# A change to a kernel

A Trainium2 kernel in raw Bass. Each change is traced through the code before it is run; then its result is given, and at the end why.

## The inputs

From the reference program:

~~~python
kernel_name = 'mk_adj_preln_d4_adj_r2_d4a346'
~~~

The reference program's inputs, by name, type and shape:

~~~text
x: float32 [4096, 128]
adj: float32 [4096, 4096]
L0_gnn_weight: float32 [128, 128]
L0_gnn_bias: float32 [128]
L1_gnn_weight: float32 [256, 128]
L2_gnn_W: float32 [128, 128]
L3_gnn_W1: float32 [128, 128]
L3_gnn_b1: float32 [128]
L3_gnn_W2: float32 [128, 128]
L3_gnn_b2: float32 [128]
~~~

## The kernel

This version passes the check below. Parts that the changes do not touch are left out, as marked.

~~~python
import numpy as np
import concourse.bass as bass
from concourse import mybir
from contextlib import ExitStack
F32, BF16, F8, I32, U32 = (mybir.dt.float32, mybir.dt.bfloat16, mybir.dt.float8e4, mybir.dt.int32,
                           mybir.dt.uint32)
ALU = mybir.AluOpType
ACT = mybir.ActivationFunctionType
AX = mybir.AxisListType.X
ts, ds = bass.ts, bass.ds
P = 128
G = 4
# ... lines 13 to 15 left out
MIN_DENOMINATOR = 1e-10
DISTANCE_EPS = 1e-10
# ... lines 18 to 23 stand in the diff
def program(nc, x, adj, w0, b0, w1, w2, w31, b31, w32, b32, out):
    N, F = x.shape
    NT = N // P
    NG = NT // G
    FE = F + 1
    FW = 3 * FE
    BPB = 512 // P
    ctx = ExitStack()
    with ctx:
        def sb(name, shape, dt):
            return ctx.enter_context(nc.sbuf_tensor(name, shape, dt))
        def sem(name):
            return ctx.enter_context(nc.semaphore(name))
        adjT_dram = nc.dram_tensor("adjT_panels", (NT, P, NT * P // 2), BF16).ap()
        feat_dram = nc.dram_tensor("pool_features", (N + 1, F), F32).ap()
        g2_dram = nc.dram_tensor("last_features", (N, F), F32).ap()
        X = sb("X", [P, NT, F], F32)
        spare = sb("partsA", [P, NT * FW], BF16)
        partsA = spare[:, :].rearrange("p (t w) -> p t w", t=NT)
        partsB = sb("partsB", [P, NT, FW], BF16)
        side = sb("side", [P, NT, F], F32)
        rows = sb("rows", [P, 2, N], F32)
        panel = sb("panel", [P, G, NT, P], F8)
# ... lines 47 to 49 left out
        gath = sb("gath", [P, 2, LIST + 8, F], F32)
        gsc = sb("gsc", [P, G, FE], F32)
        rem = sb("rem", [P, G, FE], F32)
        agg = sb("agg", [P, G, FE], F32)
        xg = sb("xg", [P, G, F], F32)
# ... lines 55 to 61 stand in the diff
        rstd = sb("rstd", [P, G], F32)
        W = {k: sb(k, [P, F], F32) for k in ("W0", "W1a", "W1b", "W2", "W31", "W32")}
        B = {k: sb(k, [P, F], F32) for k in ("b0", "b31", "b32")}
        ident = sb("ident", [P, P], F32)
# ... lines 66 to 69 left out
        block_code = sb("block_code", [P, NT, 7], BF16)
        eps_ln = sb("eps_ln", [P, 1], F32)
        eps_dist = sb("eps_dist", [P, 1], F32)
        ones_col = sb("ones_col", [P, 1], F32)
# ... lines 74 to 91 stand in the diff
        general_mask, general_cap = hT[:, 0:64], hT[:, 64:128]
        general_new, general_acc = hn[:, 0, :], hn[:, 1, :]
# ... lines 94 to 97 left out
        sqg = sb("sqg", [P, G], F32)
        sqh = sb("sqh", [P, G], F32)
# ... lines 100 to 113 stand in the diff
        SDEG = sb("SDEG", [P, NT], F32)
        SSTD = sb("SSTD", [P, NT], F32)
        D2INV = sb("D2INV", [P, NT], F32)
        sg = sb("sg", [P, G, TOP], F32)
        bank = [ctx.enter_context(nc.psum_tensor(f"bank{i}", [P, 512], F32)) for i in range(8)]
        psT, psW, psV = bank[6], bank[7], bank[5]
        sq_junk = bank[4][:, :].rearrange("p (q f) -> p q f", q=G)
        s_loaded = sem("inputs_loaded")
        s_const = sem("constants_ready")
# ... lines 123 to 132 left out
        s_gsc = sem("operand_ready")
# ... lines 134 to 142 left out
        s_code_used = sem("codes_used")
        s_list = sem("list_chain")
        s_prod = sem("product_in_psum")
        s_agg = sem("product_taken")
        s_lprod = sem("layer_product_in_psum")
        s_sum = sem("layer_product_taken")
# ... lines 149 to 155 stand in the diff
        s_gen_used = sem("general_chunk_used")
        s_gen = sem("general_chain")
        s_load = [sem(f"panel_loaded{i}") for i in range(G)]
        s_tri = sem("first_codes_in_psum")
        s_first = sem("first_chunk_ready")
        s_fp = sem("first_features_in_psum")
# ... lines 162 to 168 stand in the diff
        s_ssh = sem("h_squares_ready")
        s_nn = sem("norms_ready")
# ... lines 171 to 194 left out
        waited = {k: sem(f"{k}_has_waited") for k in ("pe", "act", "dve", "pool")}
        block = ctx.enter_context(nc.Block())
        class Count:
            def __init__(self, base):
                self.base, self.k = base, 0
            def up(self):
                self.k += 1
                return self.base + self.k
# ... lines 203 to 206 left out
        def grp(t, g):
            return t[:, ds(g * G, G)]
        def turns(eng, body, first=0):
            body(first, True)
            with eng.Fori(first + 1, NG) as g:
                body(g, False)
        @block.sync
        def _(sp):
# ... lines 215 to 217 left out
            sp.dma_start(X[:, :, :], x.rearrange("(t p) f -> p t f", p=P)).then_inc(s_loaded, 16)
            for t, a in loads:
                sp.dma_start(t[:, :], a).then_inc(s_loaded, 16)
            for k, a in (("b0", b0), ("b31", b31), ("b32", b32)):
                sp.dma_start(B[k][:, :], a.partition_broadcast(P)).then_inc(s_loaded, 16)
            sp.wait_ge(s_const, 1)
            sp.dma_start(feat_dram[N:N + 1, :], zero_row[:, :]).then_inc(s_loaded, 16)
            def load_rows(g, q, peeled):
                t = g * G + q
                if not (peeled and q < 2):
                    sp.wait_ge(s_tr, 4 * (t - 1))
                sp.dma_start(rows[:, q % 2, :], adj[ts(t, P), :]).then_inc(s_rows[q % 2], 16)
            def store_panel(g, q):
                t = g * G + q
                sp.wait_ge(s_panel, 4 * (t + 1) + 2)
                sp.dma_start(adjT_dram[ds(t, 1), :, :].rearrange("a p n -> p (a n)"),
                             panel[:, q, :, :].rearrange("p b i -> p (b i)").bitcast(BF16)).then_inc(s_stored[q], 16)
            def turn(g, peeled):
                for q in range(G):
                    load_rows(g, q, peeled)
                    if not (peeled and q == 0):
                        if q:
                            store_panel(g, q - 1)
                        else:
                            store_panel(g - 1, G - 1)
            turns(sp, turn)
            store_panel(NG - 1, G - 1)
            for q in range(G):
# ... lines 246 to 252 stand in the diff
                        m = t * (N // 64) + c
                        sp.wait_ge(s_gen_used, m + 1)
                        sp.dma_start(general_mask[:, :], adj[ts(t, P), ts(c, 64)]).then_inc(s_gen_m, 16)
                        sp.dma_start(rows[:, :, :].rearrange("p a n -> p (a n)"),
                                     feat_dram[ts(c, 64), :].rearrange("j f -> (j f)").partition_broadcast(P)
                                     ).then_inc(s_gen_f, 16)
            def load_panel(g, q):
                sp.dma_start(panel[:, q, :, :].rearrange("p b i -> p (b i)").bitcast(BF16),
                             adjT_dram[ds(g * G + q, 1), :, :].rearrange("a p n -> p (a n)")
                             ).then_inc(s_load[q], 16)
            def turn(g, peeled):
                for q in range(G):
                    if not peeled:
                        sp.wait_ge(s_tri, 8 * (g * G + q - G + 1))
                    load_panel(g, q)
            turns(sp, turn)
            for ps in range(1, 5):
                def turn(g, peeled):
                    for q in range(G):
                        if peeled and ps == 1:
                            sp.wait_ge(s_tri, 8 * (NT - G + q + 1))
                        else:
                            sp.wait_ge(s_lprod, (g + (ps - 1) * NG) * G + q - G + 1)
                        load_panel(g, q)
                turns(sp, turn)
# ... lines 278 to 284 stand in the diff
                pe.wait_ge(s_norm, n + 1)
                for q in range(G):
                    i = pe.transpose(psT[:, q * P:(q + 1) * P], hn[:, q, :], ident[:, :])
                i.then_inc(s_hTp, 1)
                pe.wait_ge(s_hT, n + 1)
                pe.wait_ge(s_gsc, m + 1)
                ws = {0: ["W0"], 1: ["W1b", "W1a"], 2: ["W2"], 3: ["W31", "W32"]}[s]
                for w, o in zip(ws, (psW, psV)):
# ... lines 293 to 298 left out
            turns(pe, lambda g, peeled: aux(0, g))
# ... lines 300 to 309 left out
            def product_chunk(g, q, c, wait_parts):
# ... lines 311 to 313 left out
                if c == 0:
                    pe.wait_ge(s_agg, t + 1)
                pe.wait_ge(s_panel, 4 * t + c // 2 + 3)
                pe.wait_ge(s_code_used, 8 * t + c + 1)
                pe.sem_inc(waited["pe"], 1)
                for b in range(BPB):
                    j = c * BPB + b
                    i = pe.matmul(bank[q % 2][:, 0:FW], panel[:, q, j, :], parts_of[0][:, j, :],
                                  start=(j == 0), stop=(j == NT - 1))
# ... lines 323 to 329 stand in the diff
                for q in range(G):
                    before = (g, q - 1) if q else (g - 1, G - 1)
                    for c in range(NT // BPB):
                        if c % 2 == 0:
                            transposes(g, q, c // 2)
                        if not (peeled and q == 0):
                            product_chunk(*before, c, peeled and q == 1)
# ... lines 337 to 344 stand in the diff
                t = g * G + q
                pe.wait_ge(s_load[q], 16 * (g + 1))
                def tri_chunk(c):
                    pe.wait_ge(s_first, 8 * t + c + 1)
                    pe.sem_inc(waited["pe"], 1)
                    i = pe.matmul(bank[2 + c % 2][:, :], tri[:, :],
                                  panel[:, q, c * BPB:(c + 1) * BPB, :].rearrange("p b i -> p (b i)"),
# ... lines 352 to 355 left out
                for c in range(NT // BPB):
                    pe.wait_ge(s_first, 8 * t + c + 3)
                    pe.wait_ge(s_fp_used, 8 * t + c + 1)
                    pe.sem_inc(waited["pe"], 1)
                    for b in range(BPB):
# ... lines 361 to 375 left out
            def product(u, g, q, ps, first_group):
                T = (g + (ps - 1) * NG) * G + q
                pe.wait_ge(s_load[q], 16 * (g + ps * NG + 1))
                pe.wait_ge(s_sum, T + 1)
                pe.sem_inc(waited["pe"], 1)
# ... lines 381 to 386 left out
            def layer(u, ps, s):
                def turn(g, peeled):
                    for q in range(G):
                        product(u, g, q, ps, peeled)
                    if not peeled and s is not None:
                        aux(s, g - 1)
# ... lines 393 to 395 left out
            pe.wait_ge(s_fp_used, 8 * NT + 2)
# ... lines 397 to 423 left out
            pe.wait_ge(s_sum, 3 * NT + 4)
            def keys(g, peeled):
                for q in range(G):
                    t = g * G + q
                    pe.wait_ge(s_zs, t + 1)
                    for c in range(8):
                        pe.wait_ge(s_keyrow, 8 * t + c + 1)
                        o = bank[c]
# ... lines 432 to 434 left out
            with pe.Fori(0, NG) as g:
                keys(g, False)
            pe.wait_ge(s_keyrow, 8 * NT + 8)
# ... lines 438 to 444 stand in the diff
                n = g + s * NG
                act.wait_ge(s_mv, n + 1)
                act.activation(std[:, :], mv[:, :, 1], ACT.Sqrt, bias=eps_ln[:, 0:1]).then_inc(s_std, 1)
            def hT_of(s, g):
                act.wait_ge(s_hTp, g + s * NG + 1)
                act.activation(hT[:, :], psT[:, :], ACT.Relu).then_inc(s_hT, 1)
            def side_of(s, g):
                act.wait_ge(s_hw, g + s * NG + 1)
                act.copy(grp(side, g), psV[:, :].rearrange("p (q f) -> p q f", q=G)).then_inc(s_side, 1)
            def split(u, g):
                m = g + u * NG
                act.wait_ge(s_gsc, m + 2)
                act.copy(part(u, g, 0), gsc[:, :, :]).then_inc(s_p0, 1)
                act.wait_ge(s_rem, m + 2)
                act.copy(part(u, g, 1), rem[:, :, :]).then_inc(s_p1, 1)
            def turn(g, peeled):
                std_of(0, g)
                hT_of(0, g)
                if not peeled:
                    split(0, g - 1)
            turns(act, turn)
            split(0, NG - 1)
            def evac_panel(g, q, first_group):
# ... lines 468 to 471 left out
                for c in range(4):
                    act.wait_ge(s_tr, 4 * t + c + 1)
                    act.sem_inc(waited["act"], 1)
# ... lines 475 to 481 left out
            def turn(g, peeled):
                for q in range(G):
                    evac_panel(g, q, peeled)
                    if q == 2 and not peeled:
                        feat_store(g - 1)
                        split(1, g - 1)
# ... lines 488 to 492 left out
            def firsts(g, q):
                t = g * G + q
                for c in range(8):
                    act.wait_ge(s_tri, 8 * t + c + 1)
                    act.sem_inc(waited["act"], 1)
                    act.activation(first[:, q % 2, c * BPB:(c + 1) * BPB, :].rearrange("p b i -> p (b i)"),
                                   bank[2 + c % 2][:, :], ACT.Relu, saturate=False).then_inc(s_first, 1)
# ... lines 500 to 506 left out
            def turn(g, peeled):
                for q in range(G):
                    firsts(g, q)
                if not peeled:
                    after(2, 1, g - 1)
                std_of(1, g)
# ... lines 513 to 527 left out
            def turn(g, peeled):
                if not peeled:
                    after(3, 2, g - 1, ball_in)
                std_of(2, g)
# ... lines 532 to 540 left out
            def turn(g, peeled):
                if not peeled:
                    after(4, 3, g - 1)
                ball_out(g)
                std_of(3, g)
            turns(act, turn)
            after(4, 3, NG - 1)
            with act.Fori(0, NG) as g:
                act.wait_ge(s_zTp, g + 1)
                act.copy(zT[:, ds(g * G * P, G * P)], psT[:, :]).then_inc(s_zT, 1)
                act.wait_ge(s_sqTp, g + 1)
                act.copy(SQT[:, ds(g * G * P, G * P)], psW[0:3, :].bitcast(BF16)[:, 0:G * P]).then_inc(s_sqT, 1)
            act.wait_ge(s_zT, NG)
            def turn(g, peeled):
                for q in range(G):
                    t = g * G + q
                    if not (peeled and q < 2):
                        act.wait_ge(s_key, 8 * (t - 1))
                    act.copy(zs[:, q % 2, :], zT[:, ts(t, P)]).then_inc(s_zs, 1)
                    act.wait_ge(s_keyused, t + 1)
                    for c in range(8):
                        act.wait_ge(s_key, 8 * t + c + 1)
                        act.copy(rows[:, q % 2, c * 512:(c + 1) * 512], bank[c][:, :]).then_inc(s_keyrow, 1)
# ... lines 564 to 570 left out
            with act.Fori(0, NG) as g:
                act.wait_ge(s_gsc, g + 5 * NG + 2)
# ... lines 573 to 576 left out
            with act.Fori(0, NG // 2) as h:
                for r in range(2):
                    g = h * 2 + r
                    act.wait_ge(s_fin, g + 1)
                    act.dma_start(out[ds(g * G * P, G * P), :].rearrange("(t p) f -> p t f", p=P),
# ... lines 582 to 585 left out
        def _(pool):
            pool.memset(zero_row[:, :], 0.0).then_inc(s_const, 1)
            pool.memset(ident[:, :], 0.0).then_inc(s_const, 1)
            pool.wait_ge(s_const, 2)
            pool.affine_select(out=ident[:, :], in_=ident[:, :], compare_op=ALU.not_equal, fill=1.0, base=0,
                               pattern=[[-1, P]], channel_multiplier=1).then_inc(s_const, 1)
            pool.iota(code_row[:, :], pattern=[[-1, P]], base=P, channel_multiplier=0,
# ... lines 593 to 598 stand in the diff
            pool.memset(ones3[:, :], 1.0)
            pool.memset(gsc[:, :, F:FE], 1.0)
            pool.memset(wide[:, :, :], 0.0).then_inc(s_const, 1)
            pool.wait_ge(s_const, 4)
            pool.tensor_copy(identb[:, :], ident[:, :]).then_inc(s_const, 1)
            pool.tensor_tensor(diag_code[:, :], ident[:, :], code_row[:, :], ALU.mult).then_inc(s_const, 1)
# ... lines 605 to 610 stand in the diff
                pool.tensor_tensor(rem[:, :, :], gsc[:, :, :], part(u, g, 0), ALU.subtract).then_inc(s_rem, 1)
# ... lines 612 to 624 stand in the diff
                pool.tensor_copy(idx_now[:, q % 2, :], IDX[:, ds(t, 1), :].rearrange("p a k -> p (a k)")
# ... lines 626 to 635 stand in the diff
                if not peeled:
                    split(2, g - 1)
            turns(pool, turn)
            split(2, NG - 1)
            for u in (3, 4):
                with pool.Fori(0, NG) as g:
                    split(u, g)
            with pool.Fori(0, NG) as g:
                split(5, g)
            pool.wait_ge(s_g2, 16 * NG)
            def last_gathers(g, q):
                t = NT + g * G + q
                pool.wait_ge(s_gath_used, t + 1)
                pool.tensor_copy(idx_now[:, q % 2, 0:TOP], TI[:, ds(g * G + q, 1), :].rearrange("p a k -> p (a k)")
                                 ).then_inc(s_idx, 1)
                pool.wait_ge(s_idx, t + 1)
                pool.sem_inc(waited["pool"], 1)
# ... lines 653 to 670 stand in the diff
                return B[k][:, :].unsqueeze(1).to_broadcast([P, G, F])
            def normalise(s, g):
# ... lines 673 to 678 left out
                dve.sem_inc(waited["dve"], 1)
# ... lines 680 to 691 left out
            def operand(s, g):
# ... lines 693 to 696 left out
                if s == 3:
                    dve.tensor_tensor(gsc[:, :, 0:F], ps, per_row(grp(DINV, g)), ALU.mult).then_inc(s_gsc, 1)
                else:
                    dve.tensor_copy(gsc[:, :, 0:F], ps).then_inc(s_gsc, 1)
            def turn(g, peeled):
                if not peeled:
                    dve.wait_ge(s_norm, g)
                    dve.wait_ge(s_hTp, g)
                dve.tensor_copy(xg[:, :, :], grp(X, g)).then_inc(s_x, 1)
                normalise(0, g)
                if not peeled:
                    operand(0, g - 1)
            turns(dve, turn)
            operand(0, NG - 1)
            def take_product(T, q):
# ... lines 712 to 733 stand in the diff
                dve.sem_inc(waited["dve"], 1)
                dve.max(listed[:, q, 0:8], rest[:, :]).then_inc(s_list, 1)
                dve.wait_ge(s_list, c.up())
                dve.scalar_tensor_tensor(rest2[:, :], rest[:, :], listed[:, q, 7:8], rest[:, :],
                                         ALU.is_lt, ALU.mult).then_inc(s_list, 1)
# ... lines 739 to 757 stand in the diff
                gsc_free(1, g)
                if isinstance(g, int) and g == 0:
# ... lines 760 to 762 left out
                dve.tensor_tensor(tmp[:, :, :], agg[:, :, 0:F], bias3("b0"), ALU.add).then_inc(s_post, 1)
                dve.wait_ge(s_post, 2 * g + 1)
                dve.wait_ge(s_y, g + 1)
                dve.tensor_scalar(gsc[:, :, 0:F], tmp[:, :, :], 0.0, None, ALU.max).then_inc(s_post, 1)
# ... lines 767 to 778 stand in the diff
            dve.tensor_reduce(missing_n[:, :], missing[:, :], axis=AX, op=ALU.add).then_inc(s_deg, 1)
# ... lines 780 to 788 stand in the diff
                with dve.Fori(0, NT) as t:
                    dve.memset(general_acc[:, :], 0.0).then_inc(s_gen, 1)
                    with dve.Fori(0, CH) as c:
# ... lines 792 to 799 left out
                        dve.tensor_tensor(feats, feats, general_cap[:, :].unsqueeze(2).to_broadcast([P, 64, F]),
                                          ALU.min).then_inc(s_gen, 1)
                        dve.wait_ge(s_gen, k + 2)
                        dve.tensor_reduce(general_new[:, :], feats.rearrange("p j f -> p f j"), axis=AX,
# ... lines 804 to 808 left out
                        dve.sem_inc(s_gen_used, 1)
                    dve.tensor_copy(wide[:, ds(t, 1), :].rearrange("p a f -> p (a f)"), general_acc[:, :]
# ... lines 811 to 814 left out
            def pooled(g, q):
                t = g * G + q
                for c in range(8):
                    dve.wait_ge(s_fp, 8 * t + c + 1)
                    dve.tensor_reduce(gath[:, q % 2, LIST + c, :],
# ... lines 820 to 828 stand in the diff
                if not peeled:
                    operand(1, g - 1)
                c = Count(2 * NG + g * 3)
                dve.wait_ge(s_gath_used, (g + 1) * G + 2)
                dve.tensor_tensor(tmp[:, :, :], tmp[:, :, :], grp(wide, g), ALU.max).then_inc(s_post, 1)
                dve.wait_ge(s_post, c.up())
                dve.tensor_tensor(tmp[:, :, :], tmp[:, :, :], per_row(grp(NOROW, g)), ALU.add).then_inc(s_post, 1)
                dve.wait_ge(s_post, c.up())
                dve.tensor_tensor(xg[:, :, :], grp(X, g), tmp[:, :, :], ALU.add).then_inc(s_x, 1)
                dve.tensor_tensor(grp(X, g), grp(X, g), tmp[:, :, :], ALU.add).then_inc(s_post, 1)
                dve.wait_ge(s_post, c.up())
                normalise(1, g)
            turns(dve, turn)
# ... lines 842 to 848 left out
            def artanh(c, x_, s_base):
# ... lines 850 to 852 left out
                dve.tensor_scalar(V[7], t_, -1.0, 1.0, ALU.mult, ALU.add).then_inc(s_hyp, 1)
# ... lines 854 to 856 left out
                dve.scalar_tensor_tensor(V[2], t_, 1.0, V[8], ALU.add, ALU.mult).then_inc(s_ratio, 1)
# ... lines 858 to 861 left out
                for k in (9, 7, 5, 3):
                    dve.scalar_tensor_tensor(V[9], V[9], 1.0 / k, t2, ALU.add, ALU.mult).then_inc(s_hyp, 1)
                    dve.wait_ge(s_hyp, c.up())
                dve.scalar_tensor_tensor(V[9], V[9], 1.0, t_, ALU.add, ALU.mult).then_inc(s_hyp, 1)
# ... lines 866 to 875 left out
                dve.tensor_tensor(V[6], V[12], V[11], ALU.add).then_inc(s_hyp, 1)
                dve.wait_ge(s_hyp, c.up())
            ISTEPS = 26
            def operand_ball(g):
# ... lines 880 to 895 left out
                dve.tensor_scalar(V[7], V[7], -1.0, 1.0, ALU.mult, ALU.add).then_inc(s_hyp, 1)
# ... lines 897 to 908 left out
                for _i in range(ISTEPS - c.k):
                    dve.sem_inc(s_hyp, 1)
                dve.tensor_tensor(gsc[:, :, 0:F], psW[:, :].rearrange("p (q f) -> p q f", q=G), per_row(V[9]),
                                  ALU.mult).then_inc(s_gsc, 1)
                dve.wait_ge(s_gsc, g + 3 * NG + 2)
            def turn(g, peeled):
                for q in range(G):
                    take_product(g * G + q, q)
                if not peeled:
                    operand_ball(g - 1)
                c = Count(5 * NG + g * 2)
                dve.wait_ge(s_sum, (g + 1) * G + 4)
                dve.wait_ge(s_side, g + 2)
                dve.tensor_tensor(tmp[:, :, :], agg[:, :, 0:F], grp(side, g), ALU.add).then_inc(s_post, 1)
                dve.wait_ge(s_post, c.up())
                dve.tensor_tensor(xg[:, :, :], grp(X, g), tmp[:, :, :], ALU.add).then_inc(s_x, 1)
                dve.tensor_tensor(grp(X, g), grp(X, g), tmp[:, :, :], ALU.add).then_inc(s_post, 1)
                dve.wait_ge(s_post, c.up())
                normalise(2, g)
                dve.wait_ge(s_norm, g + 2 * NG + 1)
                half_square(g)
# ... lines 930 to 932 left out
            def ball_out(g):
# ... lines 934 to 976 left out
                for _i in range(OSTEPS - c.k):
                    dve.sem_inc(s_hyp, 1)
            def turn(g, peeled):
                for q in range(G):
                    take_product((g + NG) * G + q, q)
                if not peeled:
                    operand(3, g - 1)
                dve.wait_ge(s_sum, (g + NG + 1) * G + 4)
                ball_out(g)
                c = Count(7 * NG + g)
                dve.tensor_tensor(xg[:, :, :], grp(X, g), tmp[:, :, :], ALU.add).then_inc(s_x, 1)
                dve.tensor_tensor(grp(X, g), grp(X, g), tmp[:, :, :], ALU.add).then_inc(s_post, 1)
                dve.wait_ge(s_post, c.up())
                normalise(3, g)
            turns(dve, turn)
            operand(3, NG - 1)
            def turn(g, peeled):
                for q in range(G):
                    take_product((g + 2 * NG) * G + q, q)
                dve.wait_ge(s_sum, (g + 2 * NG + 1) * G + 4)
                if not peeled:
                    dve.wait_ge(s_zTp, g)
                    dve.wait_ge(s_sqTp, g)
                c = Count(8 * NG + g * 12)
                dve.tensor_tensor(tmp[:, :, :], agg[:, :, 0:F], per_row(grp(DINV, g)), ALU.mult).then_inc(s_post, 1)
                dve.wait_ge(s_post, c.up())
                dve.tensor_tensor(tmp[:, :, :], tmp[:, :, :], bias3("b31"), ALU.add).then_inc(s_post, 1)
                dve.wait_ge(s_post, c.up())
                dve.scalar_tensor_tensor(xg[:, :, :], tmp[:, :, :], SLOPE, tmp[:, :, :], ALU.mult, ALU.max).then_inc(s_z, 1)
                dve.wait_ge(s_z, g + 1)
                for q in range(G):
                    dve.scalar_tensor_tensor(relu_junk[:, q, :], xg[:, q, :], 1.0, xg[:, q, :], ALU.mult,
                                             ALU.mult, accum_out=sqg[:, q:q + 1]).then_inc(s_post, 1)
                    dve.wait_ge(s_post, c.up())
                dve.tensor_copy(grp(SQ, g), sqg[:, :]).then_inc(s_post, 1)
                dve.wait_ge(s_post, c.up())
                dve.tensor_scalar(sqh[:, :], sqg[:, :], -0.5, None, ALU.mult).then_inc(s_post, 1)
                dve.wait_ge(s_post, c.up())
                dve.tensor_copy(sqp[:, :, 0], sqh[:, :]).then_inc(s_post, 1)
                dve.wait_ge(s_post, c.up())
                dve.tensor_tensor(sqr[:, :], sqh[:, :], sqp[:, :, 0], ALU.subtract).then_inc(s_post, 1)
                dve.wait_ge(s_post, c.up())
                dve.tensor_copy(sqp[:, :, 1], sqr[:, :]).then_inc(s_post, 1)
                dve.wait_ge(s_post, c.up())
                dve.tensor_tensor(sqp[:, :, 2], sqr[:, :], sqp[:, :, 1], ALU.subtract).then_inc(s_post, 1)
                dve.wait_ge(s_post, c.up())
                assert c.k == 12
                dve.sem_inc(s_sqp, 1)
            turns(dve, turn)
            def turn(g, peeled):
                for q in range(G):
                    t = g * G + q
                    dve.wait_ge(s_keyrow, 8 * (t + 1) + 8)
                    dve.sem_inc(waited["dve"], 1)
                    dve.max(top_v[:, q, :], rows[:, q % 2, :]).then_inc(s_top, 1)
                    dve.wait_ge(s_top, t + 1)
                    dve.sem_inc(waited["dve"], 1)
                    dve.max_index(top_i[:, q, :], top_v[:, q, :], rows[:, q % 2, :]).then_inc(s_keyused, 1)
                dve.wait_ge(s_keyused, (g + 1) * G + 2)
                dve.tensor_copy(grp(TK, g), top_v[:, :, 0:TOP]).then_inc(s_topi, 1)
                dve.tensor_copy(grp(TI, g), top_i[:, :, 0:TOP]).then_inc(s_topi, 1)
                dve.wait_ge(s_topi, 2 * (g + 1))
            turns(dve, turn)
            sq_all = SQ[:, :].unsqueeze(2).to_broadcast([P, NT, TOP])
            dve.scalar_tensor_tensor(D2[:, :, :], TK[:, :, :], -2.0, sq_all, ALU.mult, ALU.add).then_inc(s_w, 1)
# ... lines 1042 to 1044 left out
            dve.tensor_reduce(SSUM[:, :], S[:, :, :], axis=AX, op=ALU.add).then_inc(s_w, 1)
            dve.wait_ge(s_w, 3)
            dve.tensor_tensor(SDEG[:, :], SSUM[:, :], DEG[:, :], ALU.add).then_inc(s_w, 1)
# ... lines 1048 to 1050 left out
            def turn(g, peeled):
                gsc_free(5, g)
                if not peeled:
                    dve.wait_ge(s_g2, 16 * g)
                dve.tensor_tensor(gsc[:, :, 0:F], grp(side, g), per_row(grp(D2INV, g)), ALU.mult).then_inc(s_gsc, 1)
            turns(dve, turn)
            def last(g, r, peeled):
                LS = 4 + 1 + G * (TOP - 1) + 1
                c = Count(g * 16)
                dve.tensor_copy(sg[:, :, :], grp(S, g)).then_inc(s_last, 1)
                dve.wait_ge(s_last, c.up())
                for q in range(G):
# ... lines 1063 to 1069 stand in the diff
                        dve.wait_ge(s_last, c.up())
                    dve.scalar_tensor_tensor(agg[:, q, 0:F], gath[:, q % 2, TOP - 1, :], sg[:, q, TOP - 1:TOP],
                                             agg[:, q, 0:F], ALU.mult, ALU.add).then_inc(s_gath_used, 1)
                dve.wait_ge(s_gath_used, NT + (g + 1) * G + 2)
                dve.tensor_tensor(tmp[:, :, :], agg[:, :, 0:F], per_row(grp(D2INV, g)), ALU.mult).then_inc(s_last, 1)
                dve.wait_ge(s_last, c.up())
                dve.tensor_tensor(tmp[:, :, :], tmp[:, :, :], bias3("b32"), ALU.add).then_inc(s_last, 1)
# ... lines 1077 to 1079 left out
                dve.tensor_tensor(fin[:, r, :, :], grp(X, g), tmp[:, :, :], ALU.add).then_inc(s_last, 1)
                dve.wait_ge(s_last, c.up())
                assert c.k == 16, c.k
                dve.sem_inc(s_fin, 1)
# ... lines 1084 to 1102 left out
~~~

## The check

Each version is built for the chip and then run in the instruction-level simulator with its race detector on. The run must end, and the outputs must be finite and agree with the reference within bounds. A version can fail by a data race, a semaphore race, a deadlock, NaN or inf, wrong values, a read of memory that it has not written, or a refusal by the build. The simulator fills memory that was never written with NaN and refuses most reads of bytes that still belong to an earlier tile. The race detector takes semaphore waits and drains, with what follows from them, as order. Queue order serves between TensorE's matmuls and transposes, except in the row-tile case below; on another engine it does not order a compute instruction's write after an earlier compute instruction's read, whatever the distance. It also counts as data races, when nothing orders them, two engines on one PSUM bank and 32-partition quadrant, reads included; two matmuls from different row tiles of one tiling mode into one bank and quadrant; and two Pool instructions in which different Q7 cores both read or both write the same 16 partitions, the cores being counted from each operand's start partition. A wait on an engine's compute instruction covers its earlier compute instructions. Most reads of SBUF or PSUM bytes last written under another tensor's name are refused, padding included.

## Change 1, to the kernel above

~~~diff
--- before.py
+++ after.py
@@ -18,6 +18,8 @@
 SLOPE = 0.1
 TOP = 4
 LIST = 16
+BASE = 8
+MORE = (9, 10, 11, 12, 14, 16)
 FLT_MAX = float(np.finfo(np.float32).max)
 BALL_CLIP = float(np.float32(1.0) - np.float32(BALL_EPS))
 ARTANH_CLIP = float(0.5 * np.log((1.0 + BALL_CLIP) / (1.0 - BALL_CLIP)))
@@ -55,7 +57,6 @@
         hn = sb("hn", [P, G, F], F32)
         hT = sb("hT", [P, G * P], F32)
         tmp = sb("tmp", [P, G, F], F32)
-        relu_junk = sb("relu_junk", [P, G, F], BF16)
         st = sb("st", [P, G, nc.vector.BN_STATS_DIM], F32)
         mv = sb("mv", [P, G, nc.vector.BN_AGGR_DIM], F32)
         std = sb("std", [P, G], F32)
@@ -74,18 +75,24 @@
         ones3 = sb("ones3", [3, P], BF16)
         zero_row = sb("zero_row", [1, F], F32)
         cand = sb("cand", [P, NT, 8], F32)
+        relu_junk = cand[:, :, :].rearrange("p b k -> p (b k)").bitcast(BF16).rearrange("p (q f) -> p q f", q=G)
         rest = sb("rest", [P, NT * 7], F32)
         rest2 = sb("rest2", [P, NT * 7], F32)
         listed = sb("listed", [P, G, LIST], F32)
         found = sb("found", [P, G, NT + LIST], F32)
-        found_n = sb("found_n", [P, G], F32)
         IDX = sb("IDX", [P, NT, LIST], I32)
         idx_now = sb("idx_now", [P, 2, LIST], I32)
         DEG = sb("DEG", [P, NT], F32)
         FOUND = sb("FOUND", [P, NT], F32)
         missing = sb("missing", [P, NT], F32)
         missing_n = sb("missing_n", [P, 1], F32)
-        flag = sb("flag", [1, 1], I32)
+        LISTN = sb("LISTN", [P, NT], F32)
+        list_idx = sb("list_idx", [P, G, LIST], I32)
+        level = sb("level", [NT, 3, len(MORE)], F32)
+        longest = sb("longest", [NT, 2], F32)
+        upto = sb("upto", [NT, NT], F32)
+        parity = sb("parity", [NT, NT], I32)
+        control = sb("control", [1, 1 + 2 * NT], I32)
         NOROW = sb("NOROW", [P, NT], F32)
         DSTD = sb("DSTD", [P, NT], F32)
         DINV = sb("DINV", [P, NT], F32)
@@ -100,14 +107,15 @@
         sqr = sb("sqr", [P, G], F32)
         sqp = sb("sqp", [P, G, 3], BF16)
         SQT = first[0:3, :, :, :].bitcast(BF16).rearrange("p a b i -> p (a b i)")
-        top_v = sb("top_v", [P, G, 8], F32)
-        top_i = sb("top_i", [P, G, 8], U32)
         D2 = rest[:, 0:NT * TOP].rearrange("p (t k) -> p t k", k=TOP)
         D2c = rest2[:, 0:NT * TOP].rearrange("p (t k) -> p t k", k=TOP)
         DR = cand[:, :, 0:TOP]
         at = 4 * P + 4 * G * F
         TK, TI, S = (spare[:, at + k * 2 * NT * TOP:at + (k + 1) * 2 * NT * TOP].bitcast(dt)
                      .rearrange("p (t k) -> p t k", k=TOP) for k, dt in ((0, F32), (1, I32), (2, F32)))
+        at += 6 * NT * TOP
+        top_v, top_i = (spare[:, at + k * 16 * G:at + (k + 1) * 16 * G].bitcast(dt)
+                        .rearrange("p (q k) -> p q k", k=8) for k, dt in ((0, F32), (1, U32)))
         zs = spare[:, 0:4 * P].bitcast(F32).rearrange("p (r c) -> p r c", r=2)
         fin = spare[:, 4 * P:4 * P + 4 * G * F].bitcast(F32).rearrange("p (r q f) -> p r q f", r=2, q=G)
         SSUM = sb("SSUM", [P, NT], F32)
@@ -149,7 +157,13 @@
         s_post = sem("post_chain")
         s_feat = sem("features_stored")
         s_deg = sem("degree_chain")
-        s_missing = sem("missing_in_psum")
+        s_found = sem("lists_counted")
+        s_upto = sem("slot_sums_ready")
+        s_counted = sem("list_counts_ready")
+        s_list_idx = sem("list_indices_chain")
+        s_listT = sem("list_counts_transposed")
+        s_long = sem("longest_chain")
+        s_missing = sem("control_in_psum")
         s_flag = sem("flag_ready")
         s_gen_m = sem("general_mask_loaded")
         s_gen_f = sem("general_features_loaded")
@@ -162,7 +176,9 @@
         s_fp_used = sem("first_features_taken")
         s_idx = sem("indices_staged")
         s_gath = [sem(f"rows_gathered{i}") for i in range(2)]
+        s_gath2 = [sem(f"nearest_gathered{i}") for i in range(2)]
         s_gath_used = sem("gathered_used")
+        s_max = sem("maxima_taken")
         s_y = sem("pooled_ready")
         s_hyp = sem("ball_chain")
         s_ssm = sem("mx_squares_ready")
@@ -246,7 +262,7 @@
                 sp.wait_ge(s_stored[q], 16 * NG)
             sp.wait_ge(s_feat, 16 * NG)
             sp.wait_ge(s_flag, 1)
-            short = sp.value_load(flag[0:1, 0:1], min_val=0, max_val=1 << 24)
+            short = sp.value_load(control[0:1, 0:1], min_val=0, max_val=1 << 24)
             with sp.If(short > 0):
                 with sp.Fori(0, NT) as t:
                     with sp.Fori(0, N // 64) as c:
@@ -278,7 +294,7 @@
             sp.wait_ge(s_g2, 16 * NG)
         @block.tensor
         def _(pe):
-            pe.wait_ge(s_const, 7)
+            pe.wait_ge(s_const, 8)
             pe.wait_ge(s_loaded, 16 * 11)
             def aux(s, g):
                 n, m = g + s * NG, g + SPLIT_OF_PREP[s] * NG
@@ -323,7 +339,7 @@
                 if c == NT // BPB - 1:
                     i.then_inc(s_prod, 1)
                 for b in range(BPB):
-                    i = pe.matmul(bank[4 + c % 2][:, b * P:(b + 1) * P], panel[:, q, c * BPB + b, :],
+                    i = pe.matmul(bank[4 + c % 4][:, b * P:(b + 1) * P], panel[:, q, c * BPB + b, :],
                                   diag_code[:, :], start=True, stop=True)
                 i.then_inc(s_code, 1)
             def turn(g, peeled):
@@ -337,8 +353,15 @@
             turns(pe, turn)
             for c in range(NT // BPB):
                 product_chunk(NG - 1, G - 1, c, False)
+            pe.wait_ge(s_code_used, 8 * NT + 4)
+            pe.wait_ge(s_counted, 2 * NG)
+            pe.transpose(psW[0:NT, 0:P], LISTN[:, :], ident[:, :]).then_inc(s_listT, 1)
             pe.wait_ge(s_deg, 3)
-            pe.matmul(psT[0:1, 0:1], missing_n[:, 0:1], ones_col[:, 0:1], start=True, stop=True
+            pe.wait_ge(s_long, 5)
+            pe.wait_ge(s_upto, 3)
+            pe.matmul(psT[0:1, 0:1], missing_n[:, 0:1], ones_col[:, 0:1], start=True, stop=True)
+            pe.matmul(psT[0:1, 1:1 + NT], longest[:, 0:1], ident[0:NT, 0:NT], start=True, stop=True)
+            pe.matmul(psT[0:1, 1 + NT:1 + 2 * NT], longest[:, 1:2], upto[:, :], start=True, stop=True
                       ).then_inc(s_missing, 1)
             pparts = parts_of[1]
             def firsts(g, q, peeled):
@@ -438,7 +461,7 @@
             layer(5, 4, None)
         @block.scalar
         def _(act):
-            act.wait_ge(s_const, 7)
+            act.wait_ge(s_const, 8)
             for s, k in ((s_panel, 2), (s_first, 2), (s_side, 1), (s_keyrow, 8)):
                 act.sem_inc(s, k)
             def std_of(s, g):
@@ -593,6 +616,7 @@
                       allow_small_or_imprecise_dtypes=True)
             pool.iota(block_code[:, :, :], pattern=[[-P, NT], [0, 7]], base=N - P, channel_multiplier=0,
                       allow_small_or_imprecise_dtypes=True)
+            pool.iota(parity[:, :], pattern=[[1, NT]], base=0, channel_multiplier=1)
             pool.memset(eps_ln[:, :], LN_EPS)
             pool.memset(eps_dist[:, :], DISTANCE_EPS)
             pool.memset(ones_col[:, :], 1.0)
@@ -605,6 +629,11 @@
             pool.affine_select(out=tri[:, :], in_=ident[:, :], compare_op=ALU.is_ge, fill=-1.0, base=0,
                                pattern=[[-1, P]], channel_multiplier=1).then_inc(s_const, 1)
             pool.sem_inc(s_rem, 1)
+            pool.sem_inc(s_found, 1)
+            for k, (k0, k1) in enumerate(zip((BASE,) + MORE, MORE)):
+                pool.memset(level[:, 0, k:k + 1], float(k0))
+                pool.memset(level[:, 1, k:k + 1], float(k1 - k0))
+            pool.memset(gath[:, :, BASE:LIST, :], 0.0).then_inc(s_const, 1)
             def split(u, g):
                 m = g + u * NG
                 pool.wait_ge(s_p0, m + 1)
@@ -612,13 +641,34 @@
                 pool.wait_ge(s_p1, m + 1)
                 pool.tensor_tensor(part(u, g, 2), rem[:, :, :], part(u, g, 1), ALU.subtract).then_inc(s_parts, 1)
                 pool.wait_ge(s_parts, m + 1)
+            pool.wait_ge(s_upto, 2)
+            pool.affine_select(out=upto[:, :], in_=upto[:, :], compare_op=ALU.is_ge, fill=0.0, base=0,
+                               pattern=[[1, NT]], channel_multiplier=-1).then_inc(s_upto, 1)
             with pool.Fori(0, NG) as g:
                 split(0, g)
-            with pool.Fori(0, NG) as g:
-                split(1, g)
+            def count_lists(g, q):
+                t = g * G + q
+                pool.wait_ge(s_list, 5 * (t + 1))
+                pool.sem_inc(waited["pool"], 1)
+                pool.tensor_scalar(found[:, q, 0:NT], cand[:, :, 0], 0.0, None, ALU.is_gt)
+                pool.tensor_scalar(found[:, q, NT:NT + LIST], listed[:, q, :], 0.0, None, ALU.is_gt).then_inc(s_found, 1)
+            def turn(g, peeled):
+                if not peeled:
+                    pool.wait_ge(s_counted, 2 * g)
+                for q in range(G):
+                    count_lists(g, q)
+                    if q == 2 and not peeled:
+                        split(1, g - 1)
+                pool.tensor_scalar(list_idx[:, :, :], listed[:, :, :], -1.0, float(N), ALU.mult, ALU.add
+                                   ).then_inc(s_list_idx, 1)
+                pool.wait_ge(s_list_idx, 2 * g + 1)
+                pool.tensor_copy(grp(IDX, g), list_idx[:, :, :]).then_inc(s_list_idx, 1)
+                pool.wait_ge(s_list_idx, 2 * g + 2)
+            turns(pool, turn)
+            split(1, NG - 1)
             pool.wait_ge(s_feat, 16 * NG)
             pool.wait_ge(s_loaded, 16 * 11)
-            pool.wait_ge(s_list, 8 * NT + 2 * NG)
+            pool.wait_ge(s_flag, 1)
             def gathers(g, q):
                 t = g * G + q
                 pool.wait_ge(s_gath_used, t + 1)
@@ -626,10 +676,17 @@
                                  ).then_inc(s_idx, 1)
                 pool.wait_ge(s_idx, t + 1)
                 pool.sem_inc(waited["pool"], 1)
-                for k in range(LIST):
+                for k in range(BASE):
                     pool.indirect_dma_start(gath[:, q % 2, k, :], None, feat_dram,
                                             bass.IndirectOffsetOnAxis(idx_now[:, q % 2, k:k + 1], axis=0)
                                             ).then_inc(s_gath[q % 2], 16)
+                longest_list = pool.value_load(control[0:1, ds(t + 1, 1)], min_val=0, max_val=LIST)
+                for k0, k1 in zip((BASE,) + MORE, MORE):
+                    with pool.If(longest_list > k0):
+                        for k in range(k0, k1):
+                            pool.indirect_dma_start(gath[:, q % 2, k, :], None, feat_dram,
+                                                    bass.IndirectOffsetOnAxis(idx_now[:, q % 2, k:k + 1], axis=0)
+                                                    ).then_inc(s_gath[q % 2], 16)
             def turn(g, peeled):
                 for q in range(G):
                     gathers(g, q)
@@ -653,18 +710,21 @@
                 for k in range(TOP):
                     pool.indirect_dma_start(gath[:, q % 2, k, :], None, g2_dram,
                                             bass.IndirectOffsetOnAxis(idx_now[:, q % 2, k:k + 1], axis=0)
-                                            ).then_inc(s_gath[q % 2], 16)
+                                            ).then_inc(s_gath2[q % 2], 16)
             with pool.Fori(0, NG) as g:
                 for q in range(G):
                     last_gathers(g, q)
         @block.vector
         def _(dve):
             V = [t[:, :] for t in v]
-            dve.wait_ge(s_const, 7)
+            dve.wait_ge(s_const, 8)
             dve.wait_ge(s_loaded, 16 * 11)
-            for s, k in ((s_gsc, 1), (s_agg, 2), (s_sum, 4), (s_code_used, 2), (s_fp_used, 2), (s_gath_used, 2),
+            for s, k in ((s_gsc, 1), (s_agg, 2), (s_sum, 4), (s_code_used, 4), (s_fp_used, 2), (s_gath_used, 2),
                          (s_keyused, 2), (s_gen_used, 1)):
                 dve.sem_inc(s, k)
+            dve.tensor_scalar(parity[:, :], parity[:, :], 1, None, ALU.bitwise_and).then_inc(s_upto, 1)
+            dve.wait_ge(s_upto, 1)
+            dve.tensor_scalar(upto[:, :], parity[:, :], -16.0, 16.0, ALU.mult, ALU.add).then_inc(s_upto, 1)
             def per_row(t2, width=F):
                 return t2.unsqueeze(2).to_broadcast([P, G, width])
             def bias3(k):
@@ -712,22 +772,24 @@
                 dve.wait_ge(s_lprod, T + 1)
                 dve.tensor_reduce(agg[:, q, :], bank[q][:, 0:FW].rearrange("p (k f) -> p f k", k=3),
                                   axis=AX, op=ALU.add).then_inc(s_sum, 1)
-            LSTEPS = 8
+            LSTEPS = 5
             def lists(g, q):
                 t = g * G + q
-                c = Count(t * LSTEPS + g * 2)
+                c = Count(t * LSTEPS)
+                dve.wait_ge(s_found, t + 1)
                 for ch in range(NT // BPB):
                     dve.wait_ge(s_code, 8 * t + ch + 1)
                     dve.sem_inc(waited["dve"], 1)
                     for b in range(BPB):
-                        i = dve.max(cand[:, ch * BPB + b, :], bank[4 + ch % 2][:, b * P:(b + 1) * P])
+                        i = dve.max(cand[:, ch * BPB + b, :], bank[4 + ch % 4][:, b * P:(b + 1) * P])
                     i.then_inc(s_code_used, 1)
                 dve.wait_ge(s_prod, t + 1)
                 dve.tensor_reduce(agg[:, q, :], bank[q % 2][:, 0:FW].rearrange("p (k f) -> p f k", k=3),
                                   axis=AX, op=ALU.add).then_inc(s_agg, 1)
-                dve.wait_ge(s_code_used, 8 * (t + 1) + 2)
+                dve.wait_ge(s_code_used, 8 * (t + 1) + 4)
                 r3 = rest[:, :].rearrange("p (b k) -> p b k", k=7)
-                dve.scalar_tensor_tensor(r3, cand[:, :, 1:8], 0.0, block_code[:, :, :], ALU.is_gt, ALU.mult).then_inc(s_list, 1)
+                dve.scalar_tensor_tensor(r3, cand[:, :, 1:8], 0.0, block_code[:, :, :], ALU.is_gt, ALU.mult
+                                         ).then_inc(s_list, 1)
                 dve.wait_ge(s_list, c.up())
                 dve.tensor_tensor(r3, r3, cand[:, :, 1:8], ALU.add).then_inc(s_list, 1)
                 dve.wait_ge(s_list, c.up())
@@ -739,19 +801,6 @@
                 dve.wait_ge(s_list, c.up())
                 dve.sem_inc(waited["dve"], 1)
                 dve.max(listed[:, q, 8:16], rest2[:, :]).then_inc(s_list, 1)
-                dve.wait_ge(s_list, c.up())
-                dve.tensor_scalar(found[:, q, 0:NT], cand[:, :, 0], 0.0, None, ALU.is_gt).then_inc(s_list, 1)
-                dve.wait_ge(s_list, c.up())
-                dve.tensor_scalar(found[:, q, NT:NT + LIST], listed[:, q, :], 0.0, None, ALU.is_gt).then_inc(s_list, 1)
-                dve.wait_ge(s_list, c.up())
-                dve.tensor_reduce(found_n[:, q:q + 1], found[:, q, :], axis=AX, op=ALU.add).then_inc(s_list, 1)
-                dve.wait_ge(s_list, c.up())
-            def lists_out(g):
-                c = Count((g * G + G) * LSTEPS + g * 2)
-                dve.tensor_scalar(grp(IDX, g), listed[:, :, :], -1.0, float(N), ALU.mult, ALU.add).then_inc(s_list, 1)
-                dve.wait_ge(s_list, c.up())
-                dve.tensor_copy(grp(FOUND, g), found_n[:, :]).then_inc(s_list, 1)
-                dve.wait_ge(s_list, c.up())
             def layer0_out(g):
                 dve.wait_ge(s_agg, (g + 1) * G + 2)
                 dve.tensor_copy(grp(DEG, g), agg[:, :, F]).then_inc(s_y, 1)
@@ -767,12 +816,30 @@
                 dve.wait_ge(s_post, 2 * g + 2)
                 dve.sem_inc(s_gsc, 1)
             def turn(g, peeled):
+                if not peeled:
+                    dve.wait_ge(s_list_idx, 2 * g)
                 for q in range(G):
                     lists(g, q)
-                lists_out(g)
                 layer0_out(g)
+                dve.wait_ge(s_found, (g + 1) * G + 1)
+                dve.sem_inc(waited["dve"], 1)
+                dve.tensor_reduce(grp(FOUND, g), found[:, :, :], axis=AX, op=ALU.add).then_inc(s_counted, 1)
+                dve.tensor_reduce(grp(LISTN, g), found[:, :, NT:NT + LIST], axis=AX, op=ALU.add
+                                  ).then_inc(s_counted, 1)
             turns(dve, turn)
             dve.wait_ge(s_y, NG)
+            dve.wait_ge(s_counted, 2 * NG)
+            dve.wait_ge(s_listT, 1)
+            dve.tensor_reduce(longest[:, 0:1], psW[0:NT, 0:P], axis=AX, op=ALU.max).then_inc(s_long, 1)
+            dve.wait_ge(s_long, 1)
+            dve.tensor_tensor(level[:, 2, :], longest[:, 0:1].to_broadcast([NT, len(MORE)]), level[:, 0, :],
+                              ALU.is_gt).then_inc(s_long, 1)
+            dve.wait_ge(s_long, 2)
+            dve.tensor_tensor(level[:, 2, :], level[:, 2, :], level[:, 1, :], ALU.mult).then_inc(s_long, 1)
+            dve.wait_ge(s_long, 3)
+            dve.tensor_reduce(longest[:, 1:2], level[:, 2, :], axis=AX, op=ALU.add).then_inc(s_long, 1)
+            dve.wait_ge(s_long, 4)
+            dve.tensor_scalar(longest[:, 1:2], longest[:, 1:2], float(BASE), None, ALU.add).then_inc(s_long, 1)
             dve.tensor_tensor(missing[:, :], DEG[:, :], FOUND[:, :], ALU.subtract).then_inc(s_deg, 1)
             dve.tensor_scalar(NOROW[:, :], DEG[:, :], 0.0, -FLT_MAX, ALU.is_equal, ALU.mult).then_inc(s_deg, 1)
             dve.wait_ge(s_deg, 2)
@@ -780,9 +847,9 @@
             dve.wait_ge(s_sstd, 1)
             dve.reciprocal(DINV[:, :], DSTD[:, :]).then_inc(s_deg, 1)
             dve.wait_ge(s_missing, 1)
-            dve.tensor_copy(flag[0:1, 0:1], psT[0:1, 0:1]).then_inc(s_flag, 1)
+            dve.tensor_copy(control[:, :], psT[0:1, 0:1 + 2 * NT]).then_inc(s_flag, 1)
             dve.wait_ge(s_flag, 1)
-            short = dve.value_load(flag[0:1, 0:1], min_val=0, max_val=1 << 24)
+            short = dve.value_load(control[0:1, 0:1], min_val=0, max_val=1 << 24)
             with dve.If(short > 0):
                 CH = N // 64
                 feats = rows[:, :, :].rearrange("p a (j f) -> p (a j) f", f=F)
@@ -820,9 +887,12 @@
                                       bank[c % 2][:, :].rearrange("p (b f) -> p f b", b=BPB),
                                       axis=AX, op=ALU.max).then_inc(s_fp_used, 1)
                 dve.wait_ge(s_fp_used, 8 * (t + 1) + 2)
-                dve.wait_ge(s_gath[q % 2], 16 * LIST * (g * 2 + q // 2 + 1))
+                gathered = dve.value_load(control[0:1, ds(t + 1 + NT, 1)], min_val=16 * BASE, max_val=16 * LIST * NT)
+                dve.wait_ge(s_gath[q % 2], gathered)
                 dve.tensor_reduce(tmp[:, q, :], gath[:, q % 2, :, :].rearrange("p k f -> p f k"), axis=AX,
-                                  op=ALU.max).then_inc(s_gath_used, 1)
+                                  op=ALU.max).then_inc(s_max, 1)
+                dve.wait_ge(s_max, t + 1)
+                dve.memset(gath[:, q % 2, BASE:LIST, :], 0.0).then_inc(s_gath_used, 1)
             def turn(g, peeled):
                 for q in range(G):
                     pooled(g, q)
@@ -1063,7 +1133,7 @@
                     t = g * G + q
                     take_product((g + 3 * NG) * G + q, q)
                     dve.wait_ge(s_sum, (g + 3 * NG) * G + q + 5)
-                    dve.wait_ge(s_gath[q % 2], 16 * LIST * NG * 2 + 16 * TOP * (g * 2 + q // 2 + 1))
+                    dve.wait_ge(s_gath2[q % 2], 16 * TOP * (g * 2 + q // 2 + 1))
                     for k in range(TOP - 1):
                         dve.scalar_tensor_tensor(agg[:, q, 0:F], gath[:, q % 2, k, :], sg[:, q, k:k + 1],
                                                  agg[:, q, 0:F], ALU.mult, ALU.add).then_inc(s_last, 1)
~~~

### Trace

1. The hunks, in order.
- Constants `BASE = 8` and `MORE`.
- `relu_junk` becomes a BF16 view of `cand`.
- `found_n` and `flag` go. `LISTN`, `list_idx`, `level`, `longest`, `upto`, `parity` and `control` come.
- `top_v` and `top_i` move into `spare`.
- New semaphores, among them `s_found`, `s_counted`, `s_list_idx`, `s_long`, `s_upto`, `s_gath2` and `s_max`.
- `s_const` waits rise from 7 to 8.
- Code products rotate over `bank[4 + c % 4]`, banks 4 to 7, with an `s_code_used` seed of 4.
- PE gains a transpose into psW and two more products into psT.
- Pool gains the counting and index work, and conditional gathers.
- Vector gains the `longest` chain, register waits on `s_gath` and a memset of `gath`.
Shapes: the key loop covers 8 chunks of 512, so N=4096, NT=32, NG=8; `psV` split by q gives F=128, FE=129, FW=387.

2. Views and space. `cand` holds 32*8 fp32 = 512 bf16 per partition, and `relu_junk` needs 4*128 = 512, which fits. `at` is 512+2048 = 2560, plus 768 is 3328; `top_v` and `top_i` take 64 each, ending at 3456 of `spare`'s 32*387 = 12384. Byte 6656 is a multiple of 4, so the bitcast is aligned. Space shrinks by about 1.3 KB and grows by about 1 KB.

3. Does `top_v` hit live split parts in `spare`? `zs`, `TK` and `TI` already live beside it in this phase. `top_v` is first written after `dve.wait_ge(s_keyrow, 8 * (t + 1) + 8)`, whose keys PE issues after `pe.wait_ge(s_sum, 3 * NT + 4)`, so the earlier layer products are complete. Which parts sit in A for the last layer is left out, but `TK` needs the same freedom. The tensor name stays `partsA`.

4. Constants. Pool's new memset of `gath[:, :, BASE:LIST, :]` adds one increment, and all three waits move to 8. The `level` memsets and the `parity` iota precede it on Pool, so that wait covers them. `parity` = k+t; Vector makes it 0 or 1, waits `s_upto` 1, then writes 16 or 0 to `upto` (count 2). Pool waits 2, keeps t-k>=0 and raises 3; PE waits 3. Vector reaches its part after `s_const` 8, which Pool has already issued: no cycle.

5. Banks 6 and 7 were psT and psW. Can the first code products overwrite the last `aux(0, 7)` results unread? For t=0, c=3 the wait is `s_code_used` >= 4, met by the seed alone. But `pe.wait_ge(s_panel, 4 * t + c // 2 + 3)` needs 3 at c=0 against a seed of 2, so one real evacuation by ScalarE. ScalarE runs those after `split(0, NG - 1)`, whose `act.wait_ge(s_gsc, m + 2)` follows Vector's psW read in `operand(0, NG - 1)`. psT was covered by `pe.wait_ge(s_hT, n + 1)`. The order follows through the chain.

6. Rotation. For index i=8t+c the prior user of the bank is i-4; its release makes the count 4+(i-3) = i+1, exactly the wait. Vector's `dve.wait_ge(s_code_used, 8 * (t + 1) + 4)` is all chunks of t. The transposes' banks are in lines left out. Each s_tr step is 8 blocks (`c // 2`); in bf16 that is one bank, in fp32 two, and the unseen lines decide whether banks 6 and 7 could be involved.

7. `LSTEPS = 5`: increments are the gated product, the add, the first max, the masked product and the second max, five; waits use up to 4. Next tile waits 5(t+1)+1. Pool waits `s_list` 5*(t+1), reads `cand` and `listed`, raises `s_found`. Vector's next tile starts with `dve.wait_ge(s_found, t + 1)`; with a seed of 1 that means t counts are finished, so `cand` is free. At t=0 the seed serves; at t=31 it needs 32 against 1+31.

8. `listed` and `found` across groups. Vector waits `s_list_idx` 2g, which includes Pool's read of `listed` in g-1. Pool waits `s_counted` 2g before refilling `found`; Vector's reductions give 2 per group after `s_found` (g+1)*4+1. `list_idx` is reused after 2g+2. On Pool every operand starts at partition 0, so cores stay with their own partitions.

9. Deadlock through `split(1, g - 1)` at q == 2? Pool's count for q=3 waits for ScalarE's split of g-1, issued after panel (g,2). PE needs at most Vector's lists of (g,1) by then, and these need Pool's count of (g,0). Vector's `layer0_out(g)` calls `gsc_free(1, g)`, and Pool reaches the split after lists (g,2), which Vector has issued earlier. No cycle. The last `split(1, NG - 1)` sits after the turns, and nothing on Vector before it depends on later Pool work.

10. Control products. PE waits `s_code_used` 260, so psT and psW are read out, and `s_counted` 16; then transposes LISTN [128,32] to psW[0:32, 0:128]. Vector reduces it after `s_listT`, and PE resumes at `s_deg` 3, `s_long` 5, `s_upto` 3, all of which Vector reaches without PE's products. Vector is then not in bank 6 or 7. The three products each start and stop, in disjoint columns of one bank; the Trainium skill's PSUM page says `first_mm` clears bits and not data, so earlier columns keep their values. All start at row 0, so queue order serves. Columns 0, 1..32 and 33..64 match `control`'s 65 words, copied after `s_missing`. Later psT writes come after `s_norm` of stage 1, behind this copy on Vector.

11. Do Pool and Vector agree on the gather count? A longest of 13 gives 8+1+1+1+1+2 = 14 on Vector; Pool's tests >8, >9, >10, >11, >12 pass, >14 fails, so 14 gathers too. A longest of 5 gives 8, a longest of 16 gives 16. `upto` sums 16 times the counts over equal parity, and t and q have equal parity because G=4. First wait: at least 128, equal to `min_val`; the most is 16*16*16 = 4096, under 8192.

12. Ungathered slots. Lists are in descending order, so slots from the count up are empty; the old code gathered the zero row there. Zeros come first from Pool's memset, later from `dve.memset(gath[:, q % 2, BASE:LIST, :], 0.0)`, behind `s_max` t+1. It raises `s_gath_used`, which Pool awaits as t+1 with seed 2, so tile t-2 has been cleared before refill. Pool's first DMA follows `s_flag`, which follows Vector's `s_const` 8 wait, so the initial memset is ordered. Slots 0 to 7 are always gathered, 16 to 23 come from the pooled maxima. No NaN.

13. Moved waits. Pool's old `s_list` wait guarded IDX; Pool now writes IDX itself and waits 2g+2. `control` is read by SP, Vector and Pool after `s_flag`. The last layer has its own `s_gath2`, counted from zero: 64*(g*2+q//2+1), matching TOP=4. The next gather into a parity waits for Vector, so a register wait can be met only by the intended DMAs.

14. Operands. Pool touches SBUF only; Vector's new PSUM reads have one PSUM input; `bitwise_and` works on int32 in and out, and the copy to `control` converts small exact integers. `relu_junk`'s other uses are partly left out, but `cand`'s last list read is behind `s_found`, and `DR` comes after the last printed use.

15. Weighing. No printed line gives a failure. The riskiest new access is code products in psT and psW, closed by the `s_panel` wait behind ScalarE's `split(0, NG - 1)`; the residual doubt is the hidden transposes' banks and the builder's view of register waits. A pass is forecast.

Verdict before the run: it passes the check (chance of passing: 77 in 100).

### Result

The version deadlocked.

~~~text
DeadlockException: Deadlock detected!
simulate(): machine quiescent with 21 timeline(s) still parked — deadlock:
  Core 0: ACT waits for PL, PL waits for DVE, DVE waits for PE, PE waits for ACT.
  The program has branches, so an instruction said to be still to come may never run.
  Core 0: ACT is stuck at I-9772 (FusedRegOps, just before kernel.py:482): remainder_ready (Sem114) is 9 and must be >= 10. PL I-5956 (TensorTensor, kernel.py:640) would add 1, but comes 5 instructions after I-5
~~~

## Trying a fix

ScalarE wants `s_rem` 10 and has 9: seed 1 plus the eight of `split(0)`, so it stands in `split(1, 0)`, after `evac_panel(1, 2)`. Pool would add the tenth, but five instructions before it is `count_lists(1, 2)`'s wait for `s_list` 35 (the message is cut there). Vector's `lists(1, 2)` needs eight code chunks. PE issues four, then likely stops in the left-out wait of `transposes(1, 3, 2)`: `s_panel` has only 2 + 28, and ScalarE, stuck, evacuates no more. The change's `if q == 2` put Pool's count of (g, 2) ahead of a split that ScalarE makes before evacuating (g, 3). Pool must reach the split needing nothing beyond lists (g, 1). Moving Pool's call to q == 1 supplies this and leaves ScalarE's order alone.

~~~diff
--- before.py
+++ after.py
@@ -658,5 +658,5 @@
                 for q in range(G):
                     count_lists(g, q)
-                    if q == 2 and not peeled:
+                    if q == 1 and not peeled:
                         split(1, g - 1)
                 pool.tensor_scalar(list_idx[:, :, :], listed[:, :, :], -1.0, float(N), ALU.mult, ALU.add
~~~

Lists (g, 1) need only the transposes of (g, 2), which ScalarE evacuates before its split, and Pool's count of (g, 0), already made. Pool then meets ScalarE in the split, and count (g, 2) follows once evacuation resumes. No semaphore total or buffer changes. The remaining risk is a fault that the deadlock hid: the register waits on `s_gath`, the conditional gathers, or `relu_junk` on `cand` in left-out lines. Chance of passing: 80 in 100.

The patched version passed the check.

The pass confirms that moving Pool's call breaks the ring; it does not show where PE stopped, a guess at a left-out wait, and the patched version was not run on a chip. The patch cures the fault and keeps the change. It gives up counting tile (g,2) on Pool before the split. `if q == 0` there, or ScalarE's split moved behind `evac_panel(g, 3)`, would by the printed order also do; neither was run.

## Why change 1 failed

An engine may wait for another only where the other can arrive without work that stands behind that wait. The rule comes from the code's semaphore waits. Before the change, Pool ran `split(1, g)` in a loop of its own, with no wait on the lists of group g + 1 in front of it. The Trainium skill's page on debugging hangs names unsatisfiable waits as a cause of hangs, so a chip would hang too (not run).

The trace in hindsight. Step 9 went wrong. It asked the right question, then closed it with "Pool reaches the split after lists (g,2), which Vector has issued earlier". Issuing is not completing: the unchecked assumption was that `lists(g, 2)` could finish while ScalarE waited. It considered what Pool's q = 3 count needs, but not the q = 2 count standing directly before the split.

The printed code shows the gap: PE's loop sets `before = (g, q - 1) if q`, so tile (g,2) is multiplied while panel (g,3) is transposed, and ScalarE's `if q == 2 and not peeled:` puts the split before that panel's evacuation.

Step 6 left the transposes' banks open without connecting them to a stalled ScalarE. Step 15 ranked the bank reuse as riskiest, while the moved split was the failing place. Step 10 also credits Vector with `s_upto` 3, which Pool raises, as step 4 says; the order it needs still holds. The patched version passed, so the check found no second fault behind the deadlock.

To carry over. When work on one engine is moved behind a count that another engine feeds, follow that count through every engine's loop order, including products issued one tile late, and check that none of them needs the engine that is waiting for the moved work.
